# A change to a kernel

A Trainium2 kernel in raw Bass. Each change is traced through the code before it is run; then its result is given, and at the end why.

## The inputs

From the reference program:

~~~python
kernel_name = 'mk_decoder_preln_d1_seqx_r4_9ea7c8'
~~~

The reference program's inputs, by name, type and shape:

~~~text
x: float32 [4, 512, 512]
ctx_1024: float32 [4, 512, 256]
L0_attn_w_qkv: float32 [768, 512]
L0_attn_b_qkv: float32 [768]
L0_attn_w_out: float32 [512, 512]
L0_attn_b_out: float32 [512]
L0_xattn_in_proj_w: float32 [512, 256]
L0_xattn_conv_w: float32 [512, 4]
L0_xattn_conv_b: float32 [512]
L0_xattn_x_proj_w: float32 [48, 512]
L0_xattn_dt_proj_w: float32 [512, 16]
L0_xattn_dt_proj_b: float32 [512]
L0_xattn_A_log: float32 [512, 16]
L0_xattn_D: float32 [512]
L0_ffn_wq: float32 [512, 2048]
L0_ffn_bq: float32 [2048]
L0_ffn_wk: float32 [512, 2048]
L0_ffn_bk: float32 [2048]
L0_ffn_wv: float32 [512, 2048]
L0_ffn_bv: float32 [2048]
L0_ffn_wo: float32 [2048, 512]
L0_ffn_bo: float32 [512]
L0_ffn_ln1_w: float32 [512]
L0_ffn_ln1_b: float32 [512]
L0_ffn_ln2_w: float32 [512]
L0_ffn_ln2_b: float32 [512]
L0_ffn_w_gate: float32 [512, 4]
L0_ffn_we1: float32 [4, 512, 512]
L0_ffn_be1: float32 [4, 512]
L0_ffn_we2: float32 [4, 512, 512]
L0_ffn_be2: float32 [4, 512]
~~~

## The kernel

This version passes the check below. Parts that the changes do not touch are left out, as marked.

~~~python
from contextlib import ExitStack
import concourse.bass as bass
from concourse import mybir
F32 = mybir.dt.float32
BF16 = mybir.dt.bfloat16
ACT = mybir.ActivationFunctionType
ALU = mybir.AluOpType
AX = mybir.AxisListType
P = 128
B, S, D = 4, 512, 512
T = S // P
KC = D // P
# ... lines 13 to 15 left out
QC = H1 // HPC
# ... lines 17 to 22 left out
DM, DI, DS, DR, DC = 256, 512, 16, 16, 4
EC = DI // P
# ... lines 25 to 27 left out
H2, HD2 = 16, 128
G2 = 4
SCALE2 = 1.0 / float(HD2) ** 0.5
NEXP = 4
# ... lines 32 to 41 left out
def chunk_order():
# ... lines 43 to 51 left out
    for e in range(NEXP):
        if e + 1 < NEXP:
# ... lines 54 to 57 left out
CHUNK_AT = {(k, i): n for n, (k, i, _) in enumerate(CHUNKS)}
CHUNK_ROW = {"v": 0, "qk": 4, "wo": 12, "w1": 16, "w2": 20}
SPLIT_IN_STEP = {s: [n for n, c in enumerate(CHUNKS)
                     if n >= NPAIR and c[0] in ("v", "qk", "wo") and min(c[2], H2 + 1) - 2 == s]
                 for s in range(H2 + 2)}
_moe = [n for n, c in enumerate(CHUNKS) if c[0] in ("w1", "w2")]
# ... lines 64 to 70 stand in the diff
JCOLS = JC + JLAG
A_OUT1 = A_MAX + QC * A_CH
A_GATE = A_OUT1 + T
# ... lines 74 to 90 left out
        _n += 1
A_HT3 = _n
A_LOGITS = A_HT3 + KC
# ... lines 94 to 99 stand in the diff
for _s in range(H2 + 2 + NEXP):
    _k = 2 if _s >= H2 + 2 or len(ring_a_units(_s)) > T + 2 else 1
    _k = min(_k, NUNIT - _n - (2 * NEXP if _s < H2 + 2 else 0))
    SCAN_BESIDE.append(list(range(_n, _n + _k)))
    _n += _k
# ... lines 105 to 111 stand in the diff
 router_in router_exp comb hm_hi hm_lo x_added dve_own act_own""".split()
class Count:
    def __init__(self, sem):
        self.sem, self.n = sem, 0
    def one(self):
        self.n += 1
        return self.sem, 1
    def now(self):
        return self.sem, self.n
def build(nc, x, ctx_t, w_qkv, w_out, in_w, xp_w, dt_w, params, bias_rows, be2, chunks, ident, causal,
          rope, out):
    with ExitStack() as ctx:
        def sb(name, shape, dt=F32):
            return ctx.enter_context(nc.sbuf_tensor(name, shape, dt))
        s_ = {n: ctx.enter_context(nc.semaphore(n)) for n in SEMS}
# ... lines 127 to 146 left out
        xt = sb("xt", [P, T, D])
        hid = sb("hid", [P, T, D])
        ys = sb("ys", [P, EC, S])
        ht = sb("ht", [P, 2, KC, S], BF16)
        bst = sb("bst", [P, T, 6])
        bmv = sb("bmv", [P, T, 2])
        rs = sb("rs", [P, 2, T])
# ... lines 154 to 180 left out
        xn = pf
# ... lines 182 to 208 left out
        h1f, _ = carve(pt0, [KC, S])
        hm, at = carve(vp0, [2, 2, KC, S], BF16)
        gf, _ = carve(at, [KC, S])
        h2f = gf
# ... lines 213 to 231 left out
        def bank_a_at(n):
            return PS[:, n % 2] if n < A_HT2 else PS[:, (0, 1, 6)[(n - A_HT2) % 3]]
# ... lines 234 to 247 left out
        for src, dst in ((w_qkv, wqkv), (w_out, wout), (in_w, inw)):
# ... lines 249 to 254 left out
        with nc.Block() as block:
# ... lines 256 to 268 left out
            def _(dve):
                for i, (st, _, hi, lo) in enumerate(stages):
                    dve.wait_ge(s_["act_own"], i + 1)
                    nc.vector.tensor_tensor(lo, st, hi, ALU.subtract).then_inc(s_["dve_own"], 1)
                dve.wait_ge(s_["act_own"], len(stages) + 3)
                nc.vector.tensor_scalar(nega[:], nega[:], -1.0, None, ALU.mult).then_inc(s_["dve_own"], 1)
# ... lines 275 to 279 left out
        def run(b, main, ssm, split=False):
            ring = NPAIR if split else NRING
            scans = [] if ssm is None else SCAN_BESIDE if main else SCAN_ALONE
# ... lines 283 to 289 stand in the diff
            B_EXP = B_SC2 + 2 * H2
            with nc.Block() as block:
                def chunk_free(eng, n):
                    kind, i, _ = CHUNKS[n]
                    if kind == "v":
                        eng.wait_ge(s_["a_full"], A_AT["v", i, T - 1] + 1)
                    elif kind == "qk":
                        eng.wait_ge(s_["a_full"], A_AT["qk", 2 * i + 1, 1] + 1)
                    elif kind == "wo":
                        eng.wait_ge(s_["a_full"], A_AT["wo", i, T - 1] + 1)
# ... lines 300 to 306 stand in the diff
                    else:
                        eng.wait_ge(s_[f"pair_in{n % NRING}"], 16 * (n // NRING + 1))
                @block.sync
                def _(sp):
                    def store_pair(n):
                        sp.dma_start(pair_d[n], pair[:, n % NPAIR]).then_inc(s_[f"pair_out{n % NPAIR}"], 16)
                    def load_chunk(n):
                        if not split:
                            if n >= NRING:
                                chunk_free(sp, n - NRING)
                            sp.dma_start(pair[:, n % NRING], pair_d[n]).then_inc(s_[f"pair_in{n % NRING}"], 16)
                            return
                        if n >= NRAW:
                            sp.wait_ge(s_["ch_lo"], n - NRAW + 1)
# ... lines 321 to 367 left out
                    if ssm is not None:
                        sp.wait_ge(s_["b_free"], B_SSM + EC + 1)
                        sp.dma_start(xd_d, xd[DR:DR + 2 * DS]).then_inc(s_["xd_out"], 16)
                    if main:
                        for n in range(ring, len(CHUNKS)):
                            load_chunk(n)
                            if n - ring == CHUNK_AT["wo", 3]:
                                sp.wait_ge(s_["a_free"], A_HT3)
                                sp.dma_start(be2s[0:NEXP], be2).then_inc(s_["be2_in"], 16)
                            if n - ring == CHUNK_AT["w1", 0] and after is not None:
                                sp.wait_ge(s_["x_added"], T)
                                sp.dma_start(xt[:], x[after]).then_inc(s_["x_in"], 16)
                        if split:
                            sp.wait_ge(s_["ch_lo"], len(CHUNKS))
                            for n in range(len(CHUNKS) - NRAW, len(CHUNKS)):
                                store_pair(n)
# ... lines 384 to 390 stand in the diff
                def _(pe):
                    A, Bn = Count(s_["a_full"]), Count(s_["b_full"])
                    def bank_a():
                        if A.n >= 2:
                            pe.wait_ge(s_["a_free"], a_before(A.n))
                        return bank_a_at(A.n)
                    def bank_b():
                        if Bn.n >= 2:
                            pe.wait_ge(s_["b_free"], Bn.n - 1)
                        return bank_b_at(Bn.n)
# ... lines 401 to 408 stand in the diff
                            last.then_inc(*A.one())
                    def feat(k, t=None):
# ... lines 411 to 418 stand in the diff
                                last = pe3(dst, lambda q: wqkv[:, q, k, P * m:P * (m + 1)], feat(k),
                                           k == 0, k == KC - 1)
                            last.then_inc(*Bn.one())
                            if m == QC:
# ... lines 423 to 427 left out
                                last.then_inc(*A.one())
# ... lines 429 to 460 left out
                        for j in range(JCOLS + T * G1 + 1):
                            n = j - JCOLS
                            rows = list(range(JROWS * j, JROWS * (j + 1))) if j < JC * QC else []
# ... lines 464 to 480 left out
                    def in_project():
                        pe.wait_ge(s_["cx_lo"], 1)
                        for e in range(EC):
# ... lines 484 to 487 left out
                            last.then_inc(*Bn.one())
                    def x_project():
                        dst = bank_b()[:, 0]
                        pe.wait_ge(s_["u_done"], EC)
                        for e in range(EC):
                            last = nc.tensor.matmul(dst[0:DR + 2 * DS], xpw[:, e], us[:, e],
                                                    start=e == 0, stop=e == EC - 1)
                        last.then_inc(*Bn.one())
                    def dt_project(e):
                        dst = bank_b()[:, 0]
                        pe.wait_ge(s_["b_free"], B_SSM + EC + 1)
                        pe.wait_ge(s_["dtw_in"], 16)
                        nc.tensor.matmul(dst, dtw[0:DR, P * e:P * (e + 1)], xd[0:DR],
# ... lines 501 to 507 stand in the diff
                            pe.wait_ge(s_["ot_in"], 16 * 4 * R1)
                            for k in range(KC):
                                last = pe3(dst, lambda q: ot[:, q, k, P * t:P * (t + 1)],
# ... lines 511 to 517 stand in the diff
                            dst = bank_a()
                            pe.wait_ge(s_["gated"], EC)
                            for e in range(EC):
                                last = nc.tensor.transpose(dst[:, P * e:P * (e + 1)],
# ... lines 522 to 529 stand in the diff
                        g = s // G2
                        if s == 0:
                            pe.wait_ge(s_["ht_lo"], KC)
                        if s % G2 == 0:
                            n = CHUNK_AT["v", g]
                            chunk_there(pe, n)
                            for t in range(T):
                                dst = bank_a()
                                for k in range(KC):
                                    last = pe3(dst, feat(k, t), lambda q: pair[:, n % ring, q, D * k:D * (k + 1)],
                                               k == 0, k == KC - 1)
                                last.then_inc(*A.one())
# ... lines 542 to 622 left out
                    def expert_out(e):
# ... lines 624 to 626 left out
                        for t in range(T):
                            dst = bank_a()
                            for i in range(KC):
                                last = pe3(dst, lambda q: hm[:, e % 2, q, i, P * t:P * (t + 1)],
                                           lambda q: pair[:, n % ring, q, D * i:D * (i + 1)],
                                           i == 0, i == KC - 1)
                            last.then_inc(*A.one())
# ... lines 634 to 636 left out
                    for t in range(T):
                        last = nc.tensor.transpose(dst[0:NEXP, P * t:P * (t + 1)], gt[:, 7, t], identf[:])
                    last.then_inc(*A.one())
                    pe.wait_ge(s_["be2_in"], 16)
                    for t in range(T):
                        dst = bank_a()
                        pe.wait_ge(s_["a_free"], A_COMB + 1)
                        nc.tensor.matmul(dst, combt[0:NEXP, t], be2s[0:NEXP], start=True,
                                         stop=True).then_inc(*A.one())
# ... lines 646 to 653 stand in the diff
                    def inv_root(stats, w=1):
                        act.wait_ge(s_["ln_stats"], stats)
                        nc.scalar.activation(ra[:, 0:w], vv[:, 0:w], ACT.Ln).then_inc(*own.one())
                        act.wait_ge(*own.now())
                        nc.scalar.activation(rs[:, 0:w], ra[:, 0:w], ACT.Exp, scale=-0.5).then_inc(s_["ln_guess"], 1)
                    def pad_in(e):
# ... lines 660 to 664 left out
                        nc.scalar.activation(xpad[:, e % 2, DC - 1:DC - 1 + S], src[:, 0],
                                             ACT.Copy).then_inc(*Bf.one())
                    def silu(e):
                        act.wait_ge(s_["conv_done"], e + 1)
                        nc.scalar.activation(us[:, e], acc[:, e % 2], ACT.Silu).then_inc(s_["u_done"], 1)
                    def softplus(e):
# ... lines 671 to 675 left out
                        nc.scalar.activation(spt[:, k, 2], src[:, 0], ACT.Relu, bias=col("dt_b", e)).then_inc(*Bf.one())
                        act.wait_ge(*own.now())
# ... lines 678 to 683 stand in the diff
                            chunk_free(act, n - NPAIR)
                            act.wait_ge(s_[f"pair_out{n % NPAIR}"], 16 * (n // NPAIR))
                        nc.scalar.activation(pair[:, n % NPAIR, 0], raw[:, n % NRAW], ACT.Copy).then_inc(s_["ch_hi"], 1)
# ... lines 687 to 689 left out
                    if not main:
                        inv_root(STATS_AFTER)
                        act.wait_ge(s_["ctx_in"], 16)
                        nc.scalar.activation(cx[:, 0], cxf, ACT.Copy).then_inc(s_["cx_hi"], 1)
# ... lines 694 to 702 stand in the diff
                                act.wait_ge(s_["q_parts"], i - 1)
                                act.wait_ge(s_["stk_out"], 16 * (i - 1))
                            nc.scalar.activation(qf[:, i % 2], src[:, 0], ACT.Identity,
                                                 bias=col("bq1", i - 1) if i else col("bk1", 0)).then_inc(*Bf.one())
                            act.wait_ge(*Bf.now())
                            nc.scalar.activation(qpt[:, i % 2, 0], qf[:, i % 2], ACT.Copy).then_inc(s_["q_part"], 1)
                            act.wait_ge(s_["q_rest"], i + 1)
                            nc.scalar.activation(qpt[:, i % 2, 1], qres[:, i % 2], ACT.Copy).then_inc(s_["q_part"], 1)
                        for n in range(NPAIR if split else 0):
                            chunk_hi(n)
                        def out_hi(g):
                            act.wait_ge(s_["o_free_norm"], g + 1)
                            nc.scalar.activation(onp[:, g, 0], on[:, g % 2], ACT.Copy).then_inc(s_["on_hi"], 1)
                        for g in range(G1):
# ... lines 717 to 725 left out
                            if g == 0 and ssm is not None:
                                act.wait_ge(s_["ctx_in"], 16)
                                nc.scalar.activation(cx[:, 0], cxf, ACT.Copy).then_inc(s_["cx_hi"], 1)
                        if ssm is not None:
# ... lines 730 to 732 left out
                    if ssm is not None:
                        silu(0)
                        for e in range(2, EC):
# ... lines 736 to 749 stand in the diff
                    if ssm is not None:
                        softplus(2)
                    if main:
                        for k in range(KC):
                            act.wait_ge(s_["a_free"], A_HT2 + k + 1)
                            nc.scalar.activation(ht[:, 0, k], h1f[:, k], ACT.Copy).then_inc(s_["ht_hi"], 1)
                    if ssm is not None:
# ... lines 757 to 784 left out
                    for s in range(H2 + 2):
# ... lines 786 to 820 left out
                        if s >= 2:
# ... lines 822 to 828 left out
                            if h >= G2 and h % G2 == 0:
                                act.wait_ge(s_["a_full"], A_AT["wo", h // G2 - 1, T - 1] + 1)
                            nc.scalar.activation(op[:, 0, h % G2], of, ACT.Copy).then_inc(s_["o_hi"], 1)
# ... lines 832 to 837 stand in the diff
                        act.wait_ge(s_["a_free"], A_HT3 + k + 1)
                        nc.scalar.activation(ht[:, 0, k], h2f[:, k], ACT.Copy).then_inc(s_["ht_hi"], 1)
# ... lines 840 to 842 left out
                    act.wait_ge(s_["a_full"], A_LOGITS + 1)
                    act.wait_ge(s_["ht_lo"], 2 * KC)
                    for e in range(NEXP):
                        for i in range(KC):
                            src = full_b()
                            if e:
                                act.wait_ge(s_["hm_lo"], KC * (e - 1) + i + 1)
# ... lines 850 to 856 stand in the diff
                            inv_root(STATS_AFTER)
# ... lines 858 to 863 stand in the diff
                def _(pool):
                    def chunk_lo(n):
                        pool.wait_ge(s_["ch_hi"], n + 1)
                        nc.gpsimd.tensor_tensor(pair[:, n % NPAIR, 1], raw[:, n % NRAW], pair[:, n % NPAIR, 0],
                                                ALU.subtract).then_inc(s_["ch_lo"], 1)
                    def add_bias(dst, o, rows):
                        if rows:
                            pool.wait_ge(s_["ln_rows"], rows)
                        for t in range(T):
                            nc.gpsimd.tensor_tensor(dst[:, t], dst[:, t], brow[:, o:o + D],
                                                    ALU.add).then_inc(s_["bias_in"], 1)
                    def features_lo(f32, n):
                        for k in range(KC):
                            pool.wait_ge(s_["ht_hi"], KC * n + k + 1)
                            nc.gpsimd.tensor_tensor(ht[:, 1, k], f32[:, k], ht[:, 0, k],
                                                    ALU.subtract).then_inc(s_["ht_lo"], 1)
                    if main:
# ... lines 881 to 884 left out
                        add_bias(xt, 0, 0)
                        for n in range(NPAIR if split else 0):
                            chunk_lo(n)
                    if ssm is not None:
                        pool.wait_ge(s_["cx_hi"], 1)
                        nc.gpsimd.tensor_tensor(cx[:, 1], cxf, cx[:, 0], ALU.subtract).then_inc(s_["cx_lo"], 1)
                    if main:
                        for g in range(G1):
                            pool.wait_ge(s_["on_hi"], g + 1)
# ... lines 894 to 900 stand in the diff
                        if i >= NU:
                            pool.wait_ge(s_["y_acc"], i - NU + 1)
                        y = ys[:, NE * u:NE * (u + 1)]
                        nc.gpsimd.tensor_tensor(y, y, bx[:, i % 2], ALU.add).then_inc(s_["y_acc"], 1)
                    def inputs(step):
                        for i in scans[step]:
# ... lines 907 to 910 left out
                            if i == 0:
                                pool.wait_ge(s_["du_done"], EC)
                                pool.wait_ge(s_["y_init"], EC)
# ... lines 914 to 919 left out
                    for s in range(H2 + 2):
# ... lines 921 to 923 left out
                        if s < H2:
                            for w in range(2):
                                pool.wait_ge(s_["rope_hi"], 2 * s + w + 1)
                                nc.gpsimd.tensor_tensor(qr[:, s % 2, w, 1], rp[:, w], qr[:, s % 2, w, 0],
                                                        ALU.subtract).then_inc(s_["rope_lo"], 1)
                        if s >= 2:
                            h = s - 2
                            pool.wait_ge(s_["o_hi"], h + 1)
                            nc.gpsimd.tensor_tensor(op[:, 1, h % G2], of, op[:, 0, h % G2],
                                                    ALU.subtract).then_inc(s_["o_lo"], 1)
                        for n in SPLIT_IN_STEP[s] if split else []:
                            chunk_lo(n)
                    if not main:
                        return
                    pool.wait_ge(s_["ln_rows"], ROWS_MOE)
                    for t in range(T):
                        nc.gpsimd.tensor_tensor(hid[:, t], hid[:, t], xt[:, t], ALU.add).then_inc(s_["x_added"], 1)
                    features_lo(h2f, 2)
                    for e in range(NEXP):
                        for i in range(KC):
                            pool.wait_ge(s_["hm_hi"], KC * e + i + 1)
                            nc.gpsimd.tensor_tensor(hm[:, e % 2, 1, i], gf[:, i], hm[:, e % 2, 0, i],
                                                    ALU.subtract).then_inc(s_["hm_lo"], 1)
# ... lines 947 to 949 left out
                    if ssm is not None:
# ... lines 951 to 953 left out
                def _(dve):
                    Af, own = Count(s_["a_free"]), Count(s_["dve_own"])
                    stats, rows = Count(s_["ln_stats"]), Count(s_["ln_rows"])
                    norms = [0]
# ... lines 958 to 966 stand in the diff
                        dve.wait_ge(*own.now())
                        nc.vector.tensor_scalar(vv[:, 0], bmv[:, :, 1], EPS, None, ALU.add).then_inc(*stats.one())
# ... lines 969 to 977 stand in the diff
                        nc.vector.tensor_tensor(rn[:, 0:w], vv[:, 0:w], rn[:, 0:w], ALU.mult).then_inc(*own.one())
                        dve.wait_ge(*own.now())
                        nc.vector.tensor_scalar(rn[:, 0:w], rn[:, 0:w], -0.5, 1.5, ALU.mult,
                                                ALU.add).then_inc(*own.one())
# ... lines 982 to 1001 stand in the diff
                            nc.vector.tensor_tensor(
                                vaug[:, t, :, 0:HD1], src[:, P * t:P * (t + 1)].rearrange("p (g d) -> p g d", d=HD1),
                                brow[:, 2 * D:2 * D + P].rearrange("p (g d) -> p g d", d=HD1),
                                ALU.add).then_inc(*sem)
                        for i in range(QC + 1):
# ... lines 1007 to 1009 left out
                            nc.vector.tensor_tensor(qres[:, i % 2], qf[:, i % 2], qpt[:, i % 2, 0],
                                                    ALU.subtract).then_inc(s_["q_rest"], 1)
                            dve.wait_ge(s_["q_part"], 2 * i + 2)
                            nc.vector.tensor_tensor(qpt[:, i % 2, 2], qres[:, i % 2], qpt[:, i % 2, 1],
                                                    ALU.subtract).then_inc(s_["q_parts"], 1)
# ... lines 1015 to 1060 left out
                    def conv(e):
# ... lines 1062 to 1065 left out
                        nc.vector.tensor_scalar(a, xpad[:, e % 2, 0:S], col("conv_w", DC * e), col("conv_b", e),
                                                ALU.mult, ALU.add).then_inc(*own.one())
                        for j in range(1, DC):
                            dve.wait_ge(*own.now())
                            sem = (s_["conv_done"], 1) if j == DC - 1 else own.one()
                            nc.vector.scalar_tensor_tensor(a, xpad[:, e % 2, j:j + S], col("conv_w", DC * e + j),
                                                           a, ALU.mult, ALU.add).then_inc(*sem)
                    def delta(e):
                        dve.wait_ge(s_["sp_log"], e + 1)
                        k = e % 2
                        nc.vector.tensor_tensor(dl[:, e], spt[:, k, 2], spt[:, k, 0],
                                                ALU.add).then_inc(s_["delta_done"], 1)
                        dve.wait_ge(s_["delta_done"], e + 1)
                        nc.vector.tensor_tensor(du[:, e], dl[:, e], us[:, e], ALU.mult).then_inc(s_["du_done"], 1)
# ... lines 1080 to 1087 stand in the diff
                        for e in range(EC):
                            conv(e)
# ... lines 1090 to 1122 stand in the diff
                            nc.vector.tensor_scalar(ys[:, e], us[:, e], col("ssm_d", e), None,
                                                    ALU.mult).then_inc(s_["y_init"], 1)
                        delta(3)
                    def scan(i):
                        s, u = divmod(i, NU)
                        k = i % 2
                        dve.wait_ge(s_["bx_done"], i + 1)
                        dve.wait_ge(s_["da_done"], NE * (i + 1))
                        flat = bx[:, k].rearrange("p e n -> p (e n)")
                        nc.vector.tensor_tensor_scan(flat, da[:, k].rearrange("p e n -> p (e n)"), flat, 0.0,
                                                     ALU.mult, ALU.add).then_inc(*own.one())
                        dve.wait_ge(*own.now())
                        dve.wait_ge(s_[f"c_in{s % 2}"], 16 * (s // 2 + 1))
                        nc.vector.tensor_tensor(bx[:, k], bx[:, k], cb[:, s % 2].unsqueeze(1).to_broadcast([P, NE, S]),
                                                ALU.mult).then_inc(s_["prod_done"], 1)
                        if main:
                            return
                        dve.wait_ge(s_["prod_done"], i + 1)
                        y = ys[:, NE * u:NE * (u + 1)]
                        if i >= NU:
                            dve.wait_ge(s_["y_acc"], i - NU + 1)
                        nc.vector.tensor_tensor(y, y, bx[:, k], ALU.add).then_inc(s_["y_acc"], 1)
                    def diagonals(h):
                        dve.wait_ge(s_["b_free"], B_SC2 + 2 * (h + 1))
                        nc.vector.reciprocal(rc[:], sm[:, h % 2]).then_inc(*own.one())
                        dve.wait_ge(*own.now())
                        nc.vector.tensor_tensor(dg, identf[:].unsqueeze(1).to_broadcast([P, T, P]),
                                                rc[:].unsqueeze(2).to_broadcast([P, T, P]),
                                                ALU.mult).then_inc(s_["p_norm"], 1)
# ... lines 1152 to 1178 left out
                    def row_maxima(h):
                        for u in range(2):
# ... lines 1181 to 1186 left out
                            dve.wait_ge(*own.now())
                            nc.vector.tensor_scalar(nbs[:, 2 * u:2 * u + 2], nmx[:, 2 * u:2 * u + 2], SCALE2, None,
                                                    ALU.mult).then_inc(s_["nmax2"], 1)
                    def add_out(g, t):
                        if t == 0:
                            if g:
                                dve.wait_ge(s_["a_free"], A_AT["wo", g - 1, T - 1] + 1)
                            else:
                                dve.wait_ge(s_["bias_in"], 2 * T)
# ... lines 1196 to 1203 stand in the diff
                            for w in range(2):
                                rope_in(s, w)
                        units = list(scans[s]) if s < H2 + 2 else []
                        for t in range(T if main else 0):
# ... lines 1208 to 1210 left out
                                row_maxima(s - 1)
                            if s > G2 and s % G2 == 2:
# ... lines 1213 to 1225 stand in the diff
                        sem = sem or own.one()
                        ins.then_inc(*sem)
                        dve.wait_ge(sem[0], 1 if sem[0] is not own.sem else own.n)
                    def over_e(a):
                        return a.unsqueeze(2).to_broadcast([P, T, NEXP])
                    tt, tr = nc.vector.tensor_tensor, nc.vector.tensor_reduce
                    nc.vector.tensor_copy(gt[:, 4], src[:, 0:T * NEXP].rearrange("p (t e) -> p t e",
                                                                                e=NEXP)).then_inc(*Af.one())
                    dve.wait_ge(*Af.now())
                    step(tr(gv[:, 0], gt[:, 4], AX.X, ALU.max))
                    tt(gt[:, 0], gt[:, 4], over_e(gv[:, 0]), ALU.subtract).then_inc(s_["router_in"], 1)
                    dve.wait_ge(s_["router_exp"], 1)
                    step(tr(gv[:, 1], gt[:, 1], AX.X, ALU.add))
                    step(nc.vector.reciprocal(gv[:, 1], gv[:, 1]))
                    step(tt(gt[:, 4], gt[:, 1], over_e(gv[:, 1]), ALU.mult))
                    for e in range(NEXP):
# ... lines 1242 to 1247 left out
                        step(tr(gt[:, 6, :, e:e + 1], gt[:, 5], AX.X, ALU.add))
                    step(nc.vector.tensor_scalar(gt[:, 6], gt[:, 6], 1.5, None, ALU.is_lt))
                    step(tr(gv[:, 2], gt[:, 4], AX.X, ALU.max))
                    tt(gt[:, 2], gt[:, 4], over_e(gv[:, 2]), ALU.subtract).then_inc(s_["router_in"], 1)
                    dve.wait_ge(s_["router_exp"], 2)
                    step(tt(gt[:, 5], gt[:, 3], gt[:, 6], ALU.mult))
                    step(tr(gv[:, 3], gt[:, 5], AX.X, ALU.add))
                    step(nc.vector.reciprocal(gv[:, 3], gv[:, 3]))
                    step(tt(gt[:, 7], gt[:, 5], over_e(gv[:, 3]), ALU.mult), (s_["comb"], 1))
                    src = full_a()
                    nc.vector.tensor_copy(combt[0:NEXP].rearrange("p t n -> p (t n)"), src[0:NEXP]).then_inc(*Af.one())
                    dve.wait_ge(s_["x_added"], T)
                    for t in range(T):
                        src = full_a()
                        nc.vector.tensor_tensor(hid[:, t], src, hid[:, t], ALU.add).then_inc(*Af.one())
# ... lines 1263 to 1279 stand in the diff
        fresh()
        with nc.Fori(1, B - 1) as b:
            run(b, main=True, ssm=b + 1)
            fresh()
        run(B - 1, main=True, ssm=None)
# ... lines 1285 to 1346 left out
~~~

## The check

Each version is built for the chip and then run in the instruction-level simulator with its race detector on. The run must end, and the outputs must be finite and agree with the reference within bounds. A version can fail by a data race, a semaphore race, a deadlock, NaN or inf, wrong values, a read of memory that it has not written, or a refusal by the build. The simulator fills memory that was never written with NaN and refuses most reads of bytes that still belong to an earlier tile.

## Change 1, to the kernel above

~~~diff
--- before.py
+++ after.py
@@ -64,7 +64,7 @@
 SPLIT_IN_STEP[H2] = [_moe[0]]
 SPLIT_IN_STEP[H2 + 1] = _moe[1:3]
 SPLIT_IN_EXPERT = {0: [_moe[3]], 1: [_moe[4]], 2: _moe[5:7], 3: [_moe[7]]}
-A_HT1, A_V1, A_MAX = 0, KC, KC + 1
+A_V1, A_MAX = 0, 1
 A_CH = HPC * T + 1
 JC, JLAG = 2 * T, 2
 JROWS = HPC * T // JC
@@ -94,6 +94,7 @@
 A_COMB = A_LOGITS + 1
 A_BE2 = A_COMB + 1
 A_EXP = A_BE2 + T
+A_NEXT = A_EXP + T * (NEXP - 1)
 NUNIT = NU * DS
 SCAN_ALONE = [list(range(NU * _s, NU * (_s + 1))) for _s in range(DS)]
 SCAN_BESIDE, _n = [], 0
@@ -105,7 +106,7 @@
 assert _n == NUNIT
 SEMS = """const_in x_in be2_in raw_in0 raw_in1 stk_out stk_in0 stk_in1 stk_in2 kst_in m_in0 m_in1 ot_in ctx_in dtw_in xd_out b_in0 b_in1 c_in0 c_in1 y_out
  a_full a_free b_full b_free o_full o_free_norm o_free_head
- ln_stats ln_guess ln_rows ht_hi ht_lo bias_in ch_hi ch_lo pair_out0 pair_out1 pair_out2 pair_in0 pair_in1 pair_in2 pair_in3 pair_in4
+ ln_stats ln_guess ln_rows ht_hi ht_lo next_hi bias_in ch_hi ch_lo pair_out0 pair_out1 pair_out2 pair_in0 pair_in1 pair_in2 pair_in3 pair_in4
  q_part q_rest q_parts m_parts ones pv1 on_hi on_lo z_silu gated
  cx_hi cx_lo pad_zero conv_done u_done sp_log delta_done du_done y_init
  da_done bx_done prod_done y_acc v_hi rope_f rope_hi rope_lo nmax2 exp2 p_norm pt_hi o_hi o_lo
@@ -283,7 +284,11 @@
             scans = scans + [[]] * (H2 + 2 + NEXP - len(scans))
             after = ssm
             STATS_GATE, STATS_TWICE, STATS_MOE, STATS_AFTER = 1, 3, 4, 5 if main else 1
-            ROWS_GATE, ROWS_HID, ROWS_XN, ROWS_MOE = T, 2 * T, 3 * T, 4 * T
+            ROWS_GATE, ROWS_XN, ROWS_HID, ROWS_MOE, ROWS_AFTER = T, 2 * T, 3 * T, 4 * T, 5 * T if main else T
+            next_at = A_NEXT if main else 0
+            skip = KC if after is not None else 0
+            def a_expert(e):
+                return A_EXP + T * e + (skip if e == NEXP - 1 else 0)
             B_SC1 = (QC + 1) if main else 0
             B_SSM = B_SC1 + (2 * T * G1 if main else 0)
             B_SC2 = B_SSM + (2 * EC + 1 if ssm is not None else 0)
@@ -300,7 +305,7 @@
                     elif kind == "w1":
                         eng.wait_ge(s_["b_full"], B_EXP + KC * (i + 1))
                     else:
-                        eng.wait_ge(s_["a_full"], A_EXP + T * (i + 1))
+                        eng.wait_ge(s_["a_full"], a_expert(i) + T)
                 def chunk_there(eng, n):
                     if split:
                         eng.wait_ge(s_["ch_lo"], n + 1)
@@ -384,7 +389,7 @@
                             for k in range(NPAIR):
                                 sp.wait_ge(s_[f"pair_out{k}"], 16 * len(range(k, len(CHUNKS), NPAIR)))
                         for t in range(T):
-                            sp.wait_ge(s_["a_free"], A_EXP + T * (NEXP - 1) + t + 1)
+                            sp.wait_ge(s_["a_free"], a_expert(NEXP - 1) + t + 1)
                             sp.dma_start(out[b, :, t], hid[:, t]).then_inc(s_["y_out"], 16)
                         sp.wait_ge(s_["y_out"], 16 * T)
                 @block.tensor
@@ -401,8 +406,7 @@
                     def to_features(rows):
                         for k in range(KC):
                             dst = bank_a()
-                            if rows:
-                                pe.wait_ge(s_["ln_rows"], rows)
+                            pe.wait_ge(s_["ln_rows"], rows)
                             for t in range(T):
                                 last = nc.tensor.transpose(dst[:, P * t:P * (t + 1)],
                                                            xn[:, t, P * k:P * (k + 1)], identf[:])
@@ -411,8 +415,6 @@
                         c = slice(0, S) if t is None else slice(P * t, P * (t + 1))
                         return lambda part: ht[:, part, k, c]
                     if main:
-                        to_features(0)
-                        pe.wait_ge(s_["a_free"], A_HT1 + KC)
                         for m in [QC] + list(range(QC)):
                             dst = bank_b()[:, 0]
                             for k in range(KC):
@@ -501,7 +503,6 @@
                                          start=True, stop=True).then_inc(*Bn.one())
                     if ssm is not None:
                         in_project()
-                        x_project()
                     if main:
                         for t in range(T):
                             dst = bank_a()
@@ -511,7 +512,8 @@
                                            lambda q: wout[:, q, k], k == 0, k == KC - 1)
                             last.then_inc(*A.one())
                     if ssm is not None:
-                        for e in range(EC - 1):
+                        x_project()
+                        for e in range(2):
                             dt_project(e)
                     if main:
                         for t in range(T):
@@ -522,8 +524,10 @@
                                                            ys[:, e, P * t:P * (t + 1)], identf[:])
                             last.then_inc(*A.one())
                     if ssm is not None:
-                        dt_project(EC - 1)
+                        for e in range(2, EC):
+                            dt_project(e)
                     if not main:
+                        to_features(ROWS_AFTER)
                         return
                     to_features(ROWS_XN)
                     def project(s):
@@ -646,8 +650,10 @@
                     for e in range(NEXP):
                         if e + 1 < NEXP:
                             expert_in(e + 1)
+                        elif after is not None:
+                            to_features(ROWS_AFTER)
                         expert_out(e)
-                    assert A.n == A_EXP + T * NEXP and Bn.n == B_EXP + KC * NEXP
+                    assert A.n == a_expert(NEXP - 1) + T and Bn.n == B_EXP + KC * NEXP
                 @block.scalar
                 def _(act):
                     Bf, own = Count(s_["b_free"]), Count(s_["act_own"])
@@ -678,6 +684,11 @@
                         nc.scalar.activation(spt[:, k, 1], spt[:, k, 0], ACT.Exp, scale=-1.0).then_inc(*own.one())
                         act.wait_ge(*own.now())
                         nc.scalar.activation(spt[:, k, 0], spt[:, k, 1], ACT.Ln, bias=col("one", 0)).then_inc(s_["sp_log"], 1)
+                    def features_next():
+                        for k in range(KC):
+                            act.wait_ge(s_["a_full"], next_at + k + 1)
+                            nc.scalar.activation(ht[:, 0, k], bank_a_at(next_at + k),
+                                                 ACT.Copy).then_inc(s_["next_hi"], 1)
                     def chunk_hi(n):
                         act.wait_ge(s_[f"raw_in{n % 2}"], 16 * (n // 2 + 1))
                         if n >= NPAIR:
@@ -694,9 +705,6 @@
                         pad_in(0)
                         pad_in(1)
                     if main:
-                        for k in range(KC):
-                            act.wait_ge(s_["a_full"], A_HT1 + k + 1)
-                            nc.scalar.activation(ht[:, 0, k], bank_a_at(A_HT1 + k), ACT.Copy).then_inc(s_["ht_hi"], 1)
                         for i in range(QC + 1):
                             src = full_b()
                             if i >= 2:
@@ -736,14 +744,17 @@
                             pad_in(e)
                             silu(e - 1)
                         silu(EC - 1)
+                    if main:
+                        inv_root(STATS_GATE)
+                    if ssm is not None:
                         src = full_b()
                         nc.scalar.activation(xd[0:DR + 2 * DS], src[0:DR + 2 * DS, 0], ACT.Copy).then_inc(*Bf.one())
+                    if main:
+                        for t in range(T):
+                            act.wait_ge(s_["ln_rows"], ROWS_GATE - T + t + 1)
+                            nc.scalar.activation(xn[:, t], xn[:, t], ACT.Silu).then_inc(s_["z_silu"], 1)
+                    if ssm is not None:
                         softplus(0)
-                    if main:
-                        inv_root(STATS_GATE)
-                        act.wait_ge(s_["ln_rows"], ROWS_GATE)
-                        nc.scalar.activation(xn, xn, ACT.Silu).then_inc(s_["z_silu"], 1)
-                    if ssm is not None:
                         softplus(1)
                     if main:
                         inv_root(STATS_TWICE, 2)
@@ -832,6 +843,7 @@
                         for n in SPLIT_IN_STEP[s] if split else []:
                             chunk_hi(n)
                     if not main:
+                        features_next()
                         return
                     inv_root(STATS_MOE)
                     for k in range(KC):
@@ -850,7 +862,7 @@
                             nc.scalar.activation(gf[:, i], src[:, 0], ACT.Gelu,
                                                  bias=col("be1", KC * e + i)).then_inc(*Bf.one())
                             if e >= 2:
-                                act.wait_ge(s_["a_full"], A_EXP + T * (e - 1))
+                                act.wait_ge(s_["a_full"], a_expert(e - 2) + T)
                             act.wait_ge(*Bf.now())
                             nc.scalar.activation(hm[:, e % 2, 0, i], gf[:, i], ACT.Copy).then_inc(s_["hm_hi"], 1)
                         if e == 2 and after is not None:
@@ -858,6 +870,8 @@
                         decays(H2 + 2 + e)
                         if e + 1 < NEXP:
                             load_states(H2 + 3 + e)
+                        elif after is not None:
+                            features_next()
                         for n in SPLIT_IN_EXPERT[e] if split else []:
                             chunk_hi(n)
                 @block.gpsimd
@@ -894,7 +908,7 @@
                             nc.gpsimd.tensor_tensor(onp[:, g, 1], on[:, g % 2], onp[:, g, 0],
                                                     ALU.subtract).then_inc(s_["on_lo"], 1)
                         features_lo(h1f, 1)
-                        add_bias(hid, D, ROWS_XN)
+                        add_bias(hid, D, ROWS_HID)
                     def add_product(i):
                         u = i % NU
                         pool.wait_ge(s_["prod_done"], i + 1)
@@ -958,9 +972,19 @@
                     def full_a():
                         dve.wait_ge(s_["a_full"], Af.n + 1)
                         return bank_a_at(Af.n)
-                    def norm_stats(src, twice=False):
-                        for t in range(T):
-                            nc.vector.bn_stats(bst[:, t], src[:, t]).then_inc(*own.one())
+                    def features_next():
+                        for k in range(KC):
+                            src = full_a()
+                            dve.wait_ge(s_["next_hi"], k + 1)
+                            nc.vector.tensor_tensor(ht[:, 1, k], src, ht[:, 0, k], ALU.subtract).then_inc(*Af.one())
+                    def norm_tile(src, t):
+                        nc.vector.bn_stats(bst[:, t], src[:, t]).then_inc(*own.one())
+                    def add_tile(dst, t):
+                        src = full_a()
+                        nc.vector.tensor_tensor(dst[:, t], src, dst[:, t], ALU.add).then_inc(*Af.one())
+                        dve.wait_ge(*Af.now())
+                        norm_tile(dst, t)
+                    def norm_stats(twice=False):
                         dve.wait_ge(*own.now())
                         for t in range(T):
                             nc.vector.bn_aggr(bmv[:, t], bst[:, t]).then_inc(*own.one())
@@ -969,9 +993,8 @@
                         if twice:
                             nc.vector.tensor_scalar(vv[:, 1], bmv[:, :, 1], 1.0 + EPS, EPS * EPS, ALU.mult,
                                                     ALU.add).then_inc(*stats.one())
-                    def norm_rows(src, dsts):
+                    def norm_root(w=1):
                         norms[0] += 1
-                        w = len(dsts)
                         dve.wait_ge(s_["ln_guess"], norms[0])
                         nc.vector.tensor_tensor(rn[:, 0:w], rs[:, 0:w], rs[:, 0:w], ALU.mult).then_inc(*own.one())
                         dve.wait_ge(*own.now())
@@ -982,20 +1005,16 @@
                         dve.wait_ge(*own.now())
                         nc.vector.tensor_tensor(rs[:, 0:w], rs[:, 0:w], rn[:, 0:w], ALU.mult).then_inc(*own.one())
                         dve.wait_ge(*own.now())
-                        for k, dst in enumerate(dsts):
-                            for t in range(T):
-                                nc.vector.tensor_scalar(dst[:, t], src[:, t], bmv[:, t, 0:1], rs[:, k, t:t + 1],
-                                                        ALU.subtract, ALU.mult).then_inc(*rows.one())
+                    def norm_rows(src, dst, k=0):
+                        for t in range(T):
+                            nc.vector.tensor_scalar(dst[:, t], src[:, t], bmv[:, t, 0:1], rs[:, k, t:t + 1],
+                                                    ALU.subtract, ALU.mult).then_inc(*rows.one())
                     def scaled_features(dst, name):
                         for k in range(KC):
                             src = full_a()
                             nc.vector.tensor_scalar(dst[:, k], src, col(name + "_w", k), col(name + "_b", k),
                                                     ALU.mult, ALU.add).then_inc(*Af.one())
                     if main:
-                        for k in range(KC):
-                            src = full_a()
-                            dve.wait_ge(s_["ht_hi"], k + 1)
-                            nc.vector.tensor_tensor(ht[:, 1, k], src, ht[:, 0, k], ALU.subtract).then_inc(*Af.one())
                         src = full_a()
                         for t in range(T):
                             sem = Af.one() if t == T - 1 else own.one()
@@ -1080,8 +1099,11 @@
                     if ssm is not None:
                         if not main:
                             dve.wait_ge(s_["x_in"], 16)
-                            norm_stats(xt)
-                            norm_rows(xt, [xn])
+                            for t in range(T):
+                                norm_tile(xt, t)
+                            norm_stats()
+                            norm_root()
+                            norm_rows(xt, xn)
                         else:
                             dve.wait_ge(s_["stk_out"], 16 * (QC + 1))
                         nc.vector.memset(xpad[:, :, 0:DC - 1], 0.0).then_inc(s_["pad_zero"], 1)
@@ -1090,33 +1112,28 @@
                     if main:
                         dve.wait_ge(s_["bias_in"], T)
                         for t in range(T):
-                            src = full_a()
-                            nc.vector.tensor_tensor(xt[:, t], src, xt[:, t], ALU.add).then_inc(*Af.one())
-                        dve.wait_ge(*Af.now())
-                        norm_stats(xt)
-                    if ssm is not None:
-                        delta(0)
-                    if main:
-                        norm_rows(xt, [xn])
+                            add_tile(xt, t)
+                        norm_stats()
+                        norm_root()
+                        norm_rows(xt, xn)
                         if ssm is not None:
                             nc.vector.memset(da[:, :, :, 0:1], 0.0).then_inc(*own.one())
-                        dve.wait_ge(s_["z_silu"], 1)
                         for e in range(EC):
+                            dve.wait_ge(s_["z_silu"], e + 1)
                             nc.vector.tensor_tensor(ys[:, e], ys[:, e], xn[:, e], ALU.mult).then_inc(s_["gated"], 1)
                         for t in range(T):
-                            src = full_a()
-                            nc.vector.tensor_tensor(xt[:, t], src, xt[:, t], ALU.add).then_inc(*Af.one())
-                        dve.wait_ge(*Af.now())
-                        norm_stats(xt, twice=True)
-                    if ssm is not None:
+                            add_tile(xt, t)
+                        norm_stats(twice=True)
+                    if ssm is not None:
+                        delta(0)
                         delta(1)
                     if main:
-                        norm_rows(xt, [hid, xn])
+                        norm_root(2)
+                        norm_rows(xt, xn, 1)
+                        scaled_features(h1f, "ln1")
+                        norm_rows(xt, hid)
                     if ssm is not None:
                         delta(2)
-                    if main:
-                        scaled_features(h1f, "ln1")
-                    if ssm is not None:
                         if not main:
                             nc.vector.memset(da[:, :, :, 0:1], 0.0).then_inc(*own.one())
                         for e in range(EC):
@@ -1196,8 +1213,6 @@
                         src = full_a()
                         nc.vector.tensor_tensor(hid[:, t], src, hid[:, t], ALU.add).then_inc(*Af.one())
                     for s in range(H2 + 3 if main else DS):
-                        if main and 2 <= s < H2 + 2:
-                            diagonals(s - 2)
                         if main and s < H2:
                             if s % G2 == 0:
                                 v_lo(s // G2)
@@ -1213,13 +1228,21 @@
                                 if units and t:
                                     scan(units.pop(0))
                                 add_out(s // G2 - 1, t)
+                                if s == H2 + 2:
+                                    dve.wait_ge(*Af.now())
+                                    norm_tile(hid, t)
+                        if len(units) and main:
+                            scan(units.pop(0))
+                        if main and 1 <= s <= H2:
+                            diagonals(s - 1)
                         for i in units:
                             scan(i)
                     if not main:
+                        features_next()
                         return
-                    dve.wait_ge(*Af.now())
-                    norm_stats(hid)
-                    norm_rows(hid, [xn])
+                    norm_stats()
+                    norm_root()
+                    norm_rows(hid, xn)
                     scaled_features(h2f, "ln2")
                     src = full_a()
                     def step(ins, sem=None):
@@ -1263,17 +1286,22 @@
                     for e in range(NEXP):
                         if e == 1 and after is not None:
                             dve.wait_ge(s_["x_in"], 16)
-                            norm_stats(xt)
+                            for t in range(T):
+                                norm_tile(xt, t)
+                            norm_stats()
                         for i in scans[H2 + 2 + e]:
                             scan(i)
                         dve.wait_ge(*Af.now())
+                        if e == NEXP - 1 and after is not None:
+                            features_next()
                         for t in range(T):
                             src = full_a()
                             nc.vector.scalar_tensor_tensor(hid[:, t], src, gt[:, 7, t, e:e + 1], hid[:, t],
                                                            ALU.mult, ALU.add).then_inc(*Af.one())
                         if e == 1 and after is not None:
-                            norm_rows(xt, [xn])
-                    assert Af.n == A_EXP + T * NEXP
+                            norm_root()
+                            norm_rows(xt, xn)
+                    assert Af.n == a_expert(NEXP - 1) + T
         run(0, main=False, ssm=0)
         fresh()
         run(0, main=True, ssm=1, split=True)
~~~

### Trace

1. The hunks, in order.
- Constants: `A_HT1` is dropped, `A_V1, A_MAX = 0, 1`, and every later A index falls by KC = 4.
- `A_NEXT` = A_EXP + 12.
- `SEMS` gains `next_hi`.
- In `run`, the ROWS constants are reordered (XN = 8, HID = 12, AFTER = 20 or 4), and `next_at`, `skip` and `a_expert` are added.
- Chunk-free and output-store waits use `a_expert`.
- PE: `to_features` always waits on `ln_rows`. The leading `to_features(0)` and its `a_free` wait go. `x_project` and `dt_project` are moved. `to_features(ROWS_AFTER)` is added at the end of the ssm-only run and before the last `expert_out`.
- ACT: `features_next` (bank A, `ht[:, 0]`, `next_hi`) is added. The HT1 loop with its KC increments of `ht_hi` goes. SiLU is done per tile (`z_silu`). `inv_root` and the xd copy are reordered.
- Pool: `add_bias(hid, D, ROWS_HID)`.
- DVE: `features_next`, `norm_tile`, `add_tile` and `norm_root`. The leading HT1 low-part loop goes, the LayerNorm sequence is reordered, and `diagonals` moves.

2. A indices. The old `A_V1` was KC = 4 and is now 0. Bank A below A_HT2 is `n % 2`, and a shift of 4 keeps parity. Above it, `(n - A_HT2) % 3` is relative, so banks are unchanged. In main with `after`, PE reaches e = 3 with A.n = A_EXP + 12 = `next_at`. Four feature banks follow, then four expert banks, ending at A_EXP + 20 = `a_expert(3) + T`, which matches both asserts. With `after` None, skip is 0 and the end is A_EXP + 16. Closed.

3. The ssm-only run. DVE gives `ln_rows` = 4 through `norm_rows(xt, xn)`, and ROWS_AFTER = 4. PE transposes k = 0, 1 into banks 0, 1. k = 2 waits on `a_free` through `a_before(2)`, whose body is left out. ACT waits `a_full` k+1, copies the bank to `ht[:, 0, k]` and raises `next_hi`. DVE waits `a_full` and `next_hi` k+1, subtracts, then raises `a_free`. So the ACT and DVE reads of one bank are ordered, and `a_free` covers both. The Trainium skill's PSUM page makes even two overlapping reads of one bank and quadrant a collision; `dve.wait_ge(s_["next_hi"], k + 1)` separates them. `ht` has both halves written when the run ends.

4. Start of the first main run (b = 0, ssm = 1, split). PE reads `feat(k)` with no wait in this block; the writes came in the previous Block. DVE's first `full_a` waits `a_full >= 1`, which PE posts at `m == QC`. The count agrees with Af.n = 0.

5. Does the reordered middle deadlock?
- PE: `in_project`, then the output projection. DVE finishes `conv(0..3)`, runs `add_tile` four times and posts `ln_stats` = 1.
- ACT, after `silu(3)`, does `inv_root(1)`, then the xd copy, which needs `x_project`. PE reaches that after the output projection with `u_done` = 4.
- `dt_project(0)` waits `b_free` B_SSM + 5, given by the xd copy. `dt_project(1)` waits B_SSM + 5 again for its bank. Neither needs softplus.
- ACT SiLU tile t waits `ln_rows` t+1. DVE gate e waits `z_silu` e+1, then `gated` = 4 lets PE transpose.
- ACT goes on to `softplus(0)` and `softplus(1)`, whose `sp_log` frees `delta(0)` and `delta(1)`. `inv_root(STATS_TWICE, 2)` waits `ln_stats` = 3, posted before the deltas.
No cycle appears among the printed waits.

6. Races in that middle. In `add_tile`, `bn_stats` reads `dst[:, t]` after `dve.wait_ge(*Af.now())`. `bn_aggr` comes after `dve.wait_ge(*own.now())`, which covers the four `bn_stats`. DVE rewrites `xn` at `norm_rows(xt, xn, 1)` only after `a_full` of the gate transposes, which came after `gated`. ACT's in-place SiLU writes ended before the gates. Ordered.

7. Features HT2. `norm_rows(xt, xn, 1)` brings `ln_rows` to 8 = ROWS_XN, and PE `to_features(ROWS_XN)` goes. DVE `scaled_features(h1f, "ln1")` raises `a_free` to A_HT2 + 4. ACT, after `softplus(2)`, waits `A_HT2 + k + 1` and does `nc.scalar.activation(ht[:, 0, k], h1f[:, k], ACT.Copy).then_inc(s_["ht_hi"], 1)`, four times. Question: what is `ht_hi` then? The HT1 loop that gave 1..4 was deleted, and its replacement raises `next_hi`. So `ht_hi` is 1, 2, 3, 4 after HT2, where it was 5..8.

8. Who waits on `ht_hi`? Pool: `pool.wait_ge(s_["ht_hi"], KC * n + k + 1)`, called as `features_lo(h1f, 1)`, which stands as a context line of the Pool hunk, and as `features_lo(h2f, 2)`. With n = 1, k = 0 the wait is for 5; n = 2 needs 9..12. The `features_lo` body lies between the hunks at 858 and 894. New minus old is +14 on both sides, so nothing there changed. Only 4 increments are available.

9. Could HT3 supply the fifth? ACT's HT3 copy waits `a_free` A_HT3 + k + 1, which needs PE through all attention steps. PE at s = 0 does `pe.wait_ge(s_["ht_lo"], KC)`, and `ht_lo` is raised only by `features_lo`. Pool waits on ACT's HT3, HT3 waits on PE, and PE waits on Pool: a cycle. The ssm-only run before it raises no `ht_hi` either, so a leftover value cannot help, whatever `fresh()` clears. The original's n = 1 fits exactly one earlier group of KC, so no left-out increment is implied.

10. Remaining places, briefly. Pool's `add_bias(hid, D, ROWS_HID)` waits 12, which matches the new order in which hid is written after `xn`, but Pool never reaches it. PE's `ht_lo` targets of KC and 2·KC still fit two groups. `diagonals(s - 1)` at 1 <= s <= H2 covers heads 0..15, as before. It, `features_next` beside the last expert, and the loop iterations all lie past the stall.

11. Weighing. Up to HT2 of the first main run, the printed lines give no race or bad read. The first certain fault, on every schedule, is Pool's wait for `ht_hi >= 5` when only 4 can arrive. DVE, PE and ACT then stall behind it. The forecast is a hang in `run(0, main=True, ssm=1, split=True)`.

Verdict before the run: it deadlocks (chance of passing: 3 in 100).

### Result

The version deadlocked.

~~~text
DeadlockException: Deadlock detected!
simulate(): machine quiescent with 23 timeline(s) still parked — deadlock:
  core 0 I-1040: parked on SemWait { wait: SyncWait { sync_type: semaphore, id: 136, ant_name: Some("ch_lo"), wait_mode: sem_ge_imm, wait_value: Some(4), wait_reg: None }, receive_overhead_ns: 0 }
  core 0 I-2021: parked on SemWait { wait: SyncWait { sync_type: semaphore, id: 132, ant_name: Some("ht_lo"), wait_mode: sem_ge_imm, wait_value: Some(4), wait_reg: None }, receive_overhead_ns: 12 }
  core 0 I-4606: parked on SemWait { wait: SyncWait { sync_type: semaphore, id: 121, ant_name: Some("a_full"), wait_mode: sem_ge_imm, wait_value: Some(146), wait_reg: None }, receive_overhead_ns: 8 }
  core 0 I-5510: parked on SemWait { wait: SyncWait { sync_type: semaphore, id: 131, ant_name: Some("ht_hi"), wait_mode: sem_ge_imm, wait_value: Some(5), wait_reg: None }, receive_overhead_ns: 35 }
[cut]
~~~

## Trying a fix

Steps 7 to 9 found it. The message shows `ht_hi` parked at 5, the Pool wait of `features_lo(h1f, 1)`, and `ht_lo` at 4, PE's wait for `KC`. Both calls' group numbers must drop by one; `h2f` would otherwise wait for 9 to 12.

~~~diff
--- before.py
+++ after.py
@@ -908,5 +908,5 @@
                             nc.gpsimd.tensor_tensor(onp[:, g, 1], on[:, g % 2], onp[:, g, 0],
                                                     ALU.subtract).then_inc(s_["on_lo"], 1)
-                        features_lo(h1f, 1)
+                        features_lo(h1f, 0)
                         add_bias(hid, D, ROWS_HID)
                     def add_product(i):
@@ -953,5 +953,5 @@
                     for t in range(T):
                         nc.gpsimd.tensor_tensor(hid[:, t], hid[:, t], xt[:, t], ALU.add).then_inc(s_["x_added"], 1)
-                    features_lo(h2f, 2)
+                    features_lo(h2f, 1)
                     for e in range(NEXP):
                         for i in range(KC):
~~~

Pool now waits for `ht_hi` 1 to 4 on `h1f` and 5 to 8 on `h2f`, exactly what ACT raises after each copy, so `ht_lo` reaches 4 and 8 as PE expects. No count or buffer is added. The risk is a fault past the old stall: the moved `diagonals`, whose readers are partly left out, or `features_next` beside the last expert. The printed counts agree, so a pass is more likely than not. Chance of passing: 80 in 100.

The patched version passed the check.

The run confirms that both groups of Pool waits are met and that nothing printed past the old stall, the moved `diagonals` and `features_next` beside the last expert included, fails the check; the patched version was not run on a chip. The patch cures the fault and gives up no overlap and no part of the change. No run tested a hunk of the change alone, so none is proven by itself.

## Why change 1 failed

The rule comes from the code: a wait must not exceed the increments that can precede it. Before the change, the four increments of ACT's first-layer copy loop let Pool's waits for 5 to 8 and 9 to 12 be met.

The repaired waits still follow ACT's write of `ht[:, 0, k]`. A chip would hang too: the Trainium skill's page on hangs names unsatisfiable semaphore waits as a cause. Not run there.

The trace in hindsight. Steps 7 to 9 decided it and hold. Recounted: `next_at` = A_EXP + 12, end A_EXP + 20, `ln_rows` 8 for `xn` and 12 for `hid`, heads 0 to 15 for `diagonals`. The message settles that no leftover `ht_hi` value helps, which step 9 argued although the body of `fresh()` is left out. Step 3 leaned on `a_before`, also left out. Step 2 says too much with "banks are unchanged": in a run with `after`, `skip` moves the last expert's four output units four places further from `A_HT2`, so each takes the next bank of the ring of three. Step 10 gives PE the `ht_lo` target 2·KC, but the printed wait for it is ACT's; any such wait of PE's is left out. Apart from these two points, the patched version's pass supports steps 2 to 6 and 10 in the simulator, including the bank A order between ACT and DVE. The trace named no second fault, and the run showed none.

To carry over. When a change removes a group of increments of a semaphore or moves them to a new one, recompute every remaining wait on the old semaphore, above all those in another engine's block whose target is built from a group index such as `KC * n + k + 1`.
